# A change to a kernel

A Trainium2 kernel in raw Bass. Each change is traced through the code before it is run; then its result is given, and at the end why.

## The inputs

From the reference program:

~~~python
kernel_name = 'mk_perceiver_d2_seqx_r4_4dc64f'
~~~

The reference program's inputs, by name, type and shape:

~~~text
x: float32 [16, 64, 256]
ctx_1024: float32 [16, 1601, 256]
L0_xattn_Wq: float32 [256, 256]
L0_xattn_bq: float32 [256]
L0_xattn_Wk: float32 [256, 256]
L0_xattn_bk: float32 [256]
L0_xattn_Wv: float32 [256, 256]
L0_xattn_bv: float32 [256]
L0_attn_in_proj_w: float32 [1024, 256]
L0_attn_in_proj_b: float32 [1024]
L0_attn_conv_w: float32 [512, 1, 4]
L0_attn_conv_b: float32 [512]
L0_attn_x_proj_w: float32 [48, 512]
L0_attn_dt_proj_w: float32 [512, 16]
L0_attn_dt_proj_b: float32 [512]
L0_attn_A_log: float32 [512, 16]
L0_attn_D_param: float32 [512]
L0_attn_out_proj_w: float32 [256, 512]
L0_attn_out_proj_b: float32 [256]
L0_ffn_W_fc: float32 [1024, 256]
L0_ffn_W_proj: float32 [256, 1024]
L1_xattn_Wq: float32 [256, 256]
L1_xattn_bq: float32 [256]
L1_xattn_Wk: float32 [256, 256]
L1_xattn_bk: float32 [256]
L1_xattn_Wv: float32 [256, 256]
L1_xattn_bv: float32 [256]
L1_xattn_Wo: float32 [256, 256]
L1_xattn_bo: float32 [256]
L1_attn_Wq: float32 [256, 256]
L1_attn_bq: float32 [256]
L1_attn_Wk: float32 [256, 256]
L1_attn_bk: float32 [256]
L1_attn_Wv: float32 [256, 256]
L1_attn_bv: float32 [256]
L1_attn_Wo: float32 [256, 256]
L1_attn_bo: float32 [256]
L1_attn_Wtq: float32 [2, 256]
L1_attn_btq: float32 [2]
L1_attn_Wfq: float32 [256, 2]
L1_attn_bfq: float32 [256]
L1_ffn_gate_w: float32 [256, 8]
L1_ffn_gate_b: float32 [8]
L1_ffn_w1: float32 [8, 256, 256]
L1_ffn_b1: float32 [8, 256]
L1_ffn_w2: float32 [8, 256, 256]
L1_ffn_b2: float32 [8, 256]
~~~

## The kernel

This version passes the check below. Parts that the changes do not touch are left out, as marked.

~~~python
from contextlib import ExitStack
import numpy as np
import concourse.bass as bass
from concourse import mybir
F32 = mybir.dt.float32
F32R = mybir.dt.float32r
BF16 = mybir.dt.bfloat16
U32 = mybir.dt.uint32
ALU = mybir.AluOpType
ACT = mybir.ActivationFunctionType
AX = mybir.AxisListType
P = 128
B, L, D = 16, 64, 256
LK = 1601
TOK = B * L
TILES = TOK // P
KD = D // P
HALF = 512
EPS = 1e-5
NEG = -3.0e38
ROWS = LK // P
MAIN = ROWS * P
REST = LK - MAIN
SC_W = [min(HALF, LK - c * HALF) for c in range(4)]
DI, DS, DTR, KC = 512, 16, 16, 4
CH = DI // P
FF = 1024
FM = FF // P
H, DH = 16, 16
HG = P // DH
DV = DH + 1
E, TOPK = 8, 2
# ... lines 33 to 44 stand in the diff
def tools(nc, ctx):
    def sb(name, shape, dt=F32):
        return ctx.enter_context(nc.sbuf_tensor(name, shape, dt))
    def ps(name, shape=(P, HALF), dt=F32):
        return ctx.enter_context(nc.psum_tensor(name, list(shape), dt))
    def sem(name):
        return ctx.enter_context(nc.semaphore(name))
    return sb, ps, sem
def col(k, name, i=0):
    a, _ = COLS[name]
    return k.cols[:, a + i:a + i + 1]
def rowvec(k, name):
    return k.rows[:, ROWV[name], :]
def tile_stats(e, k, t):
    pick = (lambda a: a[:, t, :]) if isinstance(t, int) else (lambda a: a[:, bass.ds(t, 1), :].squeeze(1))
    return e.bn_stats(pick(k.stats), pick(k.x))
def load_columns(e, k, i, r):
    e.dma_start(k.cT[r][:, :, :, :], k.ctxT[2 * i:2 * i + 2].rearrange("b (c p) n -> p b c n", p=P)
                ).then_inc(k.s_dT[r], 16)
def load_rows(e, k, i, r):
    e.dma_start(k.cN[r][:, :, :, :], k.ctx[2 * i:2 * i + 2, 0:MAIN, :].rearrange("b (p c) d -> p b c d", c=ROWS)
                ).then_inc(k.s_dN[r], 16)
def load_rest(e, k):
    e.dma_start(k.cR[0:64, :, :], k.ctx[:, MAIN:MAIN + 64, :].rearrange("b p d -> p b d")).then_inc(k.s_dR, 16)
    e.dma_start(k.cR[64:REST, :, :], k.ctx[:, MAIN + 64:LK, :].rearrange("b p d -> p b d")).then_inc(k.s_dR, 16)
NORMED = (range(0, 4), range(4, 7), range(7, 8))
def project_in(e, k, n, dst):
    c, h = n % CH, n // CH % 2
    at = (n // (2 * CH) * CH + c) * P
    for kt in range(KD):
        i = e.matmul(dst, k.w_in[:, kt, at:at + P], k.xT[:, kt, h * HALF:(h + 1) * HALF], start=kt == 0, stop=kt == 1)
    return i
def xb(k, n):
    if n % 4 >= 2:
        return k.xz[:, n % 2, :]
    t = 4 * (n // 4) + 2 * (n % 2)
    return k.xn[:, t:t + 2, :].rearrange("p t d -> p (t d)")
def cross_attention(nc, k, loads):
    scale = 1.0 / float(D) ** 0.5
    with ExitStack() as ctx:
        sb, ps, sem = tools(nc, ctx)
        qT = k.xn[:, :, :].rearrange("p t d -> p (t d)").rearrange("p (c n) -> p c n", c=KD)
# ... lines 87 to 96 left out
        on = sb("on", [P, D])
        onT = sb("onT", [P, KD, P])
        S = ps("S", [P, 4 * HALF])
# ... lines 100 to 137 left out
        bank = [S[:, i * HALF:(i + 1) * HALF] for i in range(4)]
# ... lines 139 to 158 left out
        def _(e):
            e.wait_ge(k.s_const, k.n_ident)
            def turn_first(half):
                for t in range(4 * half, 4 * half + 4):
                    e.wait_ge(s_x0, t + 1)
                    for c in range(KD):
                        i = e.transpose(bank[t // 2][:, (2 * (t % 2) + c) * P:(2 * (t % 2) + c + 1) * P],
                                        prob[half][:, (t % 4) * D + c * P:(t % 4) * D + (c + 1) * P], k.ident[:, :])
                    if t % 2:
                        i.then_inc(s_t0, 1)
            def project(half):
# ... lines 170 to 181 left out
                for t in range(4 * half, 4 * half + 4):
                    for c in range(KD):
                        i = e.matmul(X[:, t:t + 1], qT[:, c, t * P:(t + 1) * P], col(k, "bk0", c),
                                     start=c == 0, stop=c == 1)
                i.then_inc(s_qb, 1)
            def turn(i, g):
                if 4 * i + g >= 2:
                    e.wait_ge(s_te, 4 * i + g - 1)
                for c in groups[g]:
                    j = e.transpose(tps[g % 2][0:n_keys(c), (c % 4) * P:(c % 4 + 1) * P], prob[i % 2][:, keys(c)],
                                    k.ident[:, :])
                j.then_inc(s_tp, 1)
            def scores(i):
# ... lines 195 to 197 left out
                for c, w in enumerate(SC_W):
# ... lines 199 to 215 left out
            def weighted(i):
# ... lines 217 to 219 left out
                for c in range(KD):
                    j = e.transpose(X[:, c * P:(c + 1) * P], on[:, c * P:(c + 1) * P], k.ident[:, :])
# ... lines 222 to 229 left out
            def turn_normed(n):
# ... lines 231 to 236 left out
                for u in range(2):
                    for c in range(KD):
                        j = e.transpose(dst[:, (2 * u + c) * P:(2 * u + c + 1) * P],
                                        k.xn[:, 2 * n + u, c * P:(c + 1) * P], k.ident[:, :])
# ... lines 241 to 282 left out
        def _(e):
            def move(half):
                for n in range(4 * half, 4 * half + 4):
                    part, m, h = pblocks[n]
                    e.wait_ge(s_pp, n + 1)
                    if part == 0:
                        e.activation(qT[:, m, h * HALF:(h + 1) * HALF], tps[n % 2][:, :], ACT.Identity,
                                     bias=col(k, "bq0", m)).then_inc(s_pe, 1)
# ... lines 291 to 343 left out
            e.activation(xb(k, 0), bank[2], ACT.Identity, bias=col(k, "inb", 0)).then_inc(s_xb, 1)
# ... lines 345 to 347 left out
        def _(e):
# ... lines 349 to 369 left out
            e.tensor_tensor(k.x[:, :, :], k.x[:, :, :],
                            rowvec(k, "bv0").unsqueeze(1).to_broadcast([P, TILES, D]), ALU.add)
# ... lines 372 to 429 left out
                    tile_stats(e, k, i - 2).then_inc(s_st, 1)
                if i == TILES:
                    deviations(1)
                if i <= TILES:
                    e.reciprocal(rinv[:, :], total[(i - 1) % 2][:, :]).then_inc(s_ri, 1)
                    e.wait_ge(s_ri, i)
                    e.wait_ge(s_pv, i)
                    if i >= 2:
                        e.wait_ge(s_ot, i - 1)
                    e.tensor_scalar(on[:, :], O[:, 0:D], rinv[:, :], None, ALU.mult).then_inc(s_on, 1)
                if i == TILES - 1:
                    normalise(0)
                if i == TILES:
                    normalise(1)
            deviations(2)
            normalise(2)
UNITS = [(h, cp) for h in range(2) for cp in range(CH // 2)]
STEPS = len(UNITS) * DS
SLOTS = 3
def load_states(e, m, g):
    h = UNITS[2 * g // DS][0]
    n = 2 * g % DS
    rows = m.b_dram[h, n:n + 2, :].rearrange("n t -> (n t)")
    e.dma_start(m.bs[g % SLOTS][:, :, :].rearrange("p n t -> p (n t)"),
                rows.unsqueeze(0).to_broadcast([P, 2 * HALF])).then_inc(m.s_bs[g % SLOTS], 16)
def mamba(nc, k, m, loads):
    with ExitStack() as ctx:
        sb, ps, sem = tools(nc, ctx)
        NB = 3
        Q = 2 * P
        dbu = [sb(f"dbu{i}", [P, 2, HALF]) for i in range(NB)]
        weighed = [sb(f"weighed{i}", [P, 4 * Q]) for i in range(2)]
        acc = [sb(f"yacc{i}", [P, Q]) for i in range(2)]
        ysb = k.xz[:, :, :].rearrange("p i n -> p (i n)")
        CT = sb("CT", [P, TILES, 2 * DS])
        S = [k.xn[:, 4:8, :].rearrange("p t d -> p (t d)")] + [k.w_in[:, i, :] for i in range(2)]
        NS = len(S)
        A = [ps(f"A{i}", [P, 2 * HALF]) for i in range(2)]
        Y = ps("Y", [P, 2 * HALF])
        T = ps("T", [P, 2 * HALF])
        acc4 = [weighed[1][:, r * HALF:(r + 1) * HALF].rearrange("p (b l) -> p b l", l=L) for r in range(2)]
# ... lines 471 to 476 stand in the diff
        s_cv = sem("m_cv")
        s_xe = sem("m_xe")
        s_rz = sem("m_rz")
        s_dl = sem("m_dl")
        s_du = sem("m_du")
        s_dup = sem("m_dup")
        s_dg = sem("m_dg")
        s_z = sem("n_z")
        s_A = sem("n_A")
        s_bu = sem("n_bu")
        s_h = sem("n_h")
        s_t = sem("n_t")
        s_e0 = sem("n_e0")
        s_e1 = sem("n_e1")
        s_q = sem("n_q")
        s_y = sem("n_y")
        s_yf = sem("n_yf")
        s_yc = sem("n_yc")
        s_tt = sem("n_tt")
        s_yg = sem("n_yg")
        s_o = sem("n_o")
        s_xa = sem("n_xa")
        s_vp = sem("n_vp")
        s_vo = sem("n_vo")
        block = ctx.enter_context(nc.Block())
        pe_steps = ([("in", n) for n in range(1, 8)] + [("xj", 0), ("in", 8), ("in", 9), ("dt", 0), ("dt", 1), ("in", 10),
                    ("dt", 2), ("dt", 3), ("in", 11), ("xj", 1), ("in", 12), ("dt", 4), ("dt", 5), ("in", 13), ("dt", 6),
                    ("dt", 7), ("in", 14), ("in", 15), ("CT", 0), ("vo", 0), ("vo", 1)])
        ac_steps = [("xb", 1), ("u", 0), ("xb", 2), ("xb", 3), ("u", 1), ("xb", 4), ("u", 2), ("xb", 5), ("xb", 6), ("u", 3),
                    ("xb", 7), ("u", 4), ("u", 5), ("gate", 0), ("gate", 1), ("u", 6), ("abs", 0), ("abs", 1), ("gate", 2),
                    ("abs", 2), ("abs", 3), ("u", 7), ("gate", 3), ("gate", 4), ("abs", 4), ("abs", 5), ("gate", 5),
                    ("abs", 6), ("abs", 7), ("gate", 6), ("gate", 7), ("exp", 1), ("exp", 0), ("ln", 0), ("ln", 1), ("ln", 2),
                    ("neg", 0), ("CT", 0)]
        pe_at = {step: i + 1 for i, step in enumerate(pe_steps)}
        ac_at = {step: i + 1 for i, step in enumerate(ac_steps)}
        halves = [m.delta[:, :, h * HALF:(h + 1) * HALF] for h in range(2)]
        def out(t, n):
            return A[t // 4][:, (t % 4) * D:(t % 4 + n) * D]
        def landed(s):
            return m.s_bs[(s // 2) % SLOTS], 16 * (s // 2 // SLOTS + 1)
        def half(a, u):
# ... lines 518 to 523 left out
        def c_of(s, q):
            return CT[:, 4 * UNITS[s // DS][0] + q, DS + s % DS:DS + s % DS + 1]
        def turned(s):
            u, n = divmod(s, DS)
            return (u - 1, (n - 4) // 2) if u and n in (4, 6) else None
        @block.sync
        def _(e):
            loads(e)
            e.wait_ge(s_xe, 2)
            e.dma_start(m.b_dram.rearrange("h n t -> n h t"), m.bc[32:32 + DS, :].rearrange("n (h t) -> n h t", h=2)
# ... lines 534 to 541 left out
        def _(e):
            def add_parts(c):
                e.wait_ge(s_fa, ac_at["ln", 2])
# ... lines 545 to 553 left out
            for s in range(STEPS):
# ... lines 555 to 560 left out
                if s % DS == 0:
                    u = s // DS
# ... lines 563 to 571 left out
                e.tensor_tensor(dbu[s % NB][:, :, :], half(m.du, s // DS), row, ALU.mult).then_inc(s_bu, 1)
        @block.scalar
        def _(e):
            by_batch = lambda a: a.rearrange("p (b l) -> p b l", l=L)[:, :, 1:L]
            def gate_part(n):
                c, h = n % CH, n // CH
                e.wait_ge(s_fp, pe_at["in", 8 + n])
                e.activation(m.sres[:, c, h * HALF:(h + 1) * HALF], zp[n % 4], ACT.Silu,
                             bias=col(k, "inb", CH + c)).then_inc(s_fa, 1)
            def keep_block(n):
                e.wait_ge(s_fp, pe_at["in", n])
                if n >= 6:
                    e.wait_ge(s_cv, 4 * (n - 4) + 4)
                e.activation(xb(k, n), zp[n % 4], ACT.Identity, bias=col(k, "inb", n % CH)).then_inc(s_fa, 1)
            def silu_u(n):
                c, h = n % CH, n // CH
                e.wait_ge(s_cv, 4 * n + 4)
                e.activation(m.u[:, c, h * HALF:(h + 1) * HALF].rearrange("p (b l) -> p b l", l=L),
                             acc4[n % 2][:, :, :], ACT.Silu).then_inc(s_fa, 1)
            def absolute(n):
                e.wait_ge(s_fp, pe_at["dt", n])
                e.activation(halves[n // CH][:, n % CH, :], dq[n % 2], ACT.Abs, bias=col(k, "dtb", n % CH)
                             ).then_inc(s_fa, 1)
# ... lines 595 to 625 left out
            e.wait_ge(s_rz, 2 * CH)
            e.wait_ge(s_fa, ac_at["abs", 7])
            a0, aw = COLS["alog"]
            e.activation(expA[:, :], k.cols[:, a0:a0 + aw], ACT.Exp).then_inc(s_fa, 1)
            e.activation(m.delta[:, :, :], m.delta[:, :, :], ACT.Exp, scale=-1.0).then_inc(s_fa, 1)
            e.wait_ge(s_fa, ac_at["exp", 0])
            for part in (halves[0][:, 0:2, :], halves[0][:, 2:4, :], halves[1]):
                e.activation(part, part, ACT.Ln, bias=1.0).then_inc(s_fa, 1)
            e.mul(m.negA[:, :, :].rearrange("p c n -> p (c n)"), expA[:, :], -1.0).then_inc(s_fa, 1)
            e.wait_ge(s_fa, ac_at["neg", 0])
            def decays(s):
                (h, cp), n = UNITS[s // DS], s % DS
                if s in (0, DS):
                    e.wait_ge(s_dl, 2 * (s // DS + 1))
                if s in (2 * DS, 3 * DS):
                    e.wait_ge(s_dup, 4 * (s // DS - 1))
                if s >= 2:
                    e.wait_ge(s_h, s - 1)
                for j in range(2):
                    c = 2 * cp + j
                    i = e.activation(by_batch(A[s % 2][:, j * HALF:(j + 1) * HALF]),
                                     by_batch(m.delta[:, c, h * HALF:(h + 1) * HALF]), ACT.Exp,
                                     scale=m.negA[:, c, n:n + 1])
                i.then_inc(s_A, 1)
            def weigh(s, b):
                e.wait_ge(s_t, 2 * s + b + 1)
                if s >= 2:
                    e.wait_ge(s_y, 2 * (s - 2) + b + 1)
                for q in (2 * b, 2 * b + 1):
                    if q < 3 or not on_dve(s):
                        i = e.activation(weighed[s % 2][:, q * Q:(q + 1) * Q], T[:, q * Q:(q + 1) * Q], ACT.Copy,
                                         scale=c_of(s, q))
                i.then_inc((s_e0, s_e1)[b], 1)
            def keep_sum(u, b):
                e.wait_ge(s_y, 2 * ((u + 1) * DS - 1) + b + 1)
                if b:
                    e.wait_ge(s_yf, u + 1)
                if u:
                    e.wait_ge(s_tt, 2 * u)
                w = slice(0, 2 * Q) if b == 0 else slice(2 * Q, 3 * Q)
                e.activation(ysb[:, w], Y[:, w], ACT.Copy).then_inc(s_yc, 1)
            e.wait_ge(s_z, 2)
# ... lines 668 to 673 stand in the diff
            for s in range(STEPS):
                if s + 2 < STEPS:
                    decays(s + 2)
                weigh(s, 1)
                u = s // DS - 1
                first = u >= 0 and s % DS == 0
                if first:
                    keep_sum(u, 0)
                weigh(s, 0)
                if first:
                    keep_sum(u, 1)
            for b in range(2):
                keep_sum(len(UNITS) - 1, b)
            e.wait_ge(s_vp, 3)
            e.activation(k.sd2[:, 0:2], k.veps2[:, 0:2], ACT.Sqrt)
        @block.vector
        def _(e):
            def convolve(n):
                c, r = n % CH, n % 2
                x = xb(k, n).rearrange("p (b l) -> p b l", l=L)
                if n:
                    e.wait_ge(s_fa, ac_at["xb", n])
                if n >= 2:
                    e.wait_ge(s_fa, ac_at["u", n - 2])
                for j in range(KC):
                    tap = col(k, "convw", c * KC + KC - 1 - j)
                    if j == 0:
                        e.tensor_scalar(acc4[r][:, :, :], x, tap, col(k, "convb", c), ALU.mult, ALU.add).then_inc(s_cv, 1)
                    else:
                        e.wait_ge(s_cv, 4 * n + j)
                        e.scalar_tensor_tensor(acc4[r][:, :, j:L], x[:, :, 0:L - j], tap, acc4[r][:, :, j:L],
                                               ALU.mult, ALU.add).then_inc(s_cv, 1)
            def keep_rows(h):
                hs = slice(h * HALF, (h + 1) * HALF)
                e.wait_ge(s_fp, pe_at["xj", h])
                e.tensor_copy(dtr[:, hs], xq[h][0:DTR, :])
                e.tensor_copy(m.bc[32:64, hs], xq[h][32:64, :]).then_inc(s_xe, 1)
            def positive(n):
                e.wait_ge(s_fp, pe_at["dt", n])
                e.wait_ge(s_fa, ac_at["abs", n])
                e.tensor_scalar(m.du[:, n % CH, n // CH * HALF:(n // CH + 1) * HALF], dq[n % 2],
                                col(k, "dtb", n % CH), 0.0, ALU.add, ALU.max).then_inc(s_rz, 1)
            def add_parts(c):
                e.wait_ge(s_fa, ac_at["ln", c // 2])
                hs = slice(0, HALF)
                e.tensor_tensor(m.delta[:, c, hs], m.delta[:, c, hs], m.du[:, c, hs], ALU.add).then_inc(s_dl, 1)
            for n in range(6):
                convolve(n)
            keep_rows(0)
            convolve(6)
            positive(0)
            positive(1)
            convolve(7)
            positive(2)
            positive(3)
            keep_rows(1)
            for c in range(CH):
                i = e.tensor_scalar(m.diagD[:, c, :], k.ident[:, :], col(k, "dpar", c), None, ALU.mult)
            i.then_inc(s_dg, 1)
            for n in range(CH, 2 * CH):
                positive(n)
            e.wait_ge(k.s_rows, 16)
            e.tensor_tensor(k.x[:, :, :], k.x[:, :, :],
                            rowvec(k, "outb").unsqueeze(1).to_broadcast([P, TILES, D]), ALU.add)
            e.wait_ge(s_fa, ac_at["abs", 7])
            e.wait_ge(s_rz, 2 * CH)
            e.wait_ge(s_xe, 2)
# ... lines 741 to 749 stand in the diff
                e.wait_ge(s_dl, c + 1)
                e.tensor_tensor(m.du[:, c, 0:HALF], m.delta[:, c, 0:HALF], m.u[:, c, 0:HALF], ALU.mult).then_inc(s_du, 1)
            for c in range(2, CH):
                add_parts(c)
            e.wait_ge(s_z, 2)
            def scan(s):
                e.wait_ge(s_A, s + 1)
                e.wait_ge(s_bu, s + 1)
                if s >= NS:
                    e.wait_ge(s_t, 2 * (s - NS) + 2)
                e.tensor_tensor_scan(S[s % NS], A[s % 2][:, :], dbu[s % NB][:, :, :].rearrange("p c n -> p (c n)"),
                                     0.0, ALU.mult, ALU.add).then_inc(s_h, 1)
            def weigh(s):
                u, n = divmod(s, DS)
                e.wait_ge(s_fa, ac_at["CT", 0])
                e.wait_ge(s_t, 2 * s + 2)
                e.wait_ge(s_e1, s + 1)
                src = T[:, 3 * Q:4 * Q]
                if n == 0:
                    i = e.tensor_scalar(acc[u % 2][:, :], src, c_of(s, 3), None, ALU.mult)
                else:
                    e.wait_ge(s_q, dve_before(s))
                    i = e.scalar_tensor_tensor(acc[u % 2][:, :], src, c_of(s, 3), acc[u % 2][:, :], ALU.mult, ALU.add)
                i.then_inc(s_q, 1)
            def close(u):
                last = (u + 1) * DS
                e.wait_ge(s_q, dve_before(last))
                e.wait_ge(s_y, 2 * last)
                if u:
                    e.wait_ge(s_tt, 2 * u)
                e.tensor_tensor(ysb[:, 3 * Q:4 * Q], acc[u % 2][:, :], Y[:, 3 * Q:4 * Q], ALU.add).then_inc(s_yf, 1)
            def gate(u, j):
                e.wait_ge(s_tt, 2 * u + j + 1)
                b = j if u == len(UNITS) - 1 else 0
                g = half(m.sres, u)[:, j, :]
                h, cp = UNITS[u]
                dst = k.gated[:, 2 * cp + j, :] if h else g
                e.tensor_tensor(dst, T[:, b * HALF:(b + 1) * HALF], g, ALU.mult).then_inc(s_yg, 1)
            scan(0)
            for s in range(STEPS):
                if s + 1 < STEPS:
# ... lines 791 to 793 left out
                if s and s % DS == 0:
                    close(s // DS - 1)
# ... lines 796 to 817 left out
        def _(e):
# ... lines 819 to 827 left out
            def turn(s, b):
                if b == 0:
# ... lines 830 to 834 left out
                    if s == 0:
                        e.wait_ge(s_fa, ac_at["CT", 0])
                        e.wait_ge(s_vo, 2)
# ... lines 838 to 840 left out
                for q in (2 * b, 2 * b + 1):
                    for j in range(2):
                        i = e.transpose(T[:, q * Q + j * P:q * Q + (j + 1) * P],
                                        S[s % NS][:, j * HALF + q * P:j * HALF + (q + 1) * P], k.ident[:, :])
                i.then_inc(s_t, 1)
            def add(s, b):
                u = s // DS
                if s % DS == 0 and u:
# ... lines 849 to 851 left out
                e.matmul(Y[:, w], k.ident[:, :], weighed[s % 2][:, w], start=False, stop=True, skip_group_check=True
                         ).then_inc(s_y, 1)
            def turn_sum(u, j):
# ... lines 855 to 857 left out
                for q in range(4):
                    i = e.transpose(T[:, b * HALF + q * P:b * HALF + (q + 1) * P], ysb[:, q * Q + j * P:q * Q + (j + 1) * P],
                                    k.ident[:, :])
                i.then_inc(s_tt, 1)
            def out_proj(t):
                for c in range(CH):
# ... lines 864 to 868 left out
            def project(n):
                if n >= 5:
                    e.wait_ge(s_fa, ac_at[("xb", n - 4) if n < 12 else ("gate", n - 12)])
                project_in(e, k, n, zp[n % 4]).then_inc(s_fp, 1)
            def x_proj(h):
                e.wait_ge(s_fa, ac_at["u", CH * h + CH - 1])
                for c in range(CH):
                    i = e.matmul(xq[h][0:64, :], k.w_xp[:, c, :], m.u[:, c, h * HALF:(h + 1) * HALF],
                                 start=c == 0, stop=c == CH - 1)
                i.then_inc(s_fp, 1)
            def dt_proj(n):
                h, c = n // CH, n % CH
                e.wait_ge(s_xe, h + 1)
                if n >= 2:
                    e.wait_ge(s_fa, ac_at["abs", n - 2])
                    e.wait_ge(s_rz, n - 1)
                e.matmul(dq[n % 2], k.w_dt[:, c * P:(c + 1) * P], dtr[:, h * HALF:(h + 1) * HALF],
                         start=True, stop=True).then_inc(s_fp, 1)
            for n in range(1, 8):
                project(n)
            x_proj(0)
            project(8)
            project(9)
            dt_proj(0)
            dt_proj(1)
            project(10)
            dt_proj(2)
            dt_proj(3)
            project(11)
            x_proj(1)
            project(12)
            dt_proj(4)
            dt_proj(5)
            project(13)
            dt_proj(6)
            dt_proj(7)
            project(14)
            project(15)
            e.wait_ge(s_fa, ac_at["gate", 2 * CH - 1])
            e.wait_ge(s_xe, 2)
            e.wait_ge(s_dg, 1)
            for t in range(TILES):
# ... lines 911 to 926 stand in the diff
                    turn(s, b)
                if s:
                    for b in range(2):
                        add(s - 1, b)
                if turned(s):
                    e.wait_ge(s_e0, s + 1)
                    turn_sum(*turned(s))
            e.wait_ge(s_yg, 2 * (len(UNITS) - 2))
            out_proj(0)
            for b in range(2):
                add(STEPS - 1, b)
            out_proj(1)
            e.wait_ge(s_e1, STEPS)
            e.wait_ge(s_q, dve_before(STEPS))
            for j in range(2):
                turn_sum(len(UNITS) - 1, j)
            for t in range(2, TILES // 2):
                out_proj(t)
QUARTERS = 4
QT = 2 * P
OPS = 14
SPAN = 32
HC = H * SPAN // P
LEAD = 3
def ffn_and_heads(nc, k):
    beta, thr, spikes = 0.9, 1.0, 5
    scale = float(DH) ** -0.5
    with ExitStack() as ctx:
        sb, ps, sem = tools(nc, ctx)
        r_sb = [sb(f"r{i}", [P, 2, QT]) for i in range(2)]
        hT = [sb(f"fhT{i}", [P, FM, QT]) for i in range(2)]
        y = [sb(f"y{i}", [P, 2 * D]) for i in range(2)]
        mem = [sb(f"mem{i}", [P, 2 * D]) for i in range(2)]
        drive, cnt = (k.xz[:, i, :] for i in range(2))
        bvT = sb("bvT", [P, KD, P])
        cvec = sb("cvec", [P, D])
        mv3 = sb("mv3", [P, TILES, 2])
        veps3 = sb("veps3", [P, TILES])
        sd3 = sb("sd3", [P, TILES])
        rstd3 = sb("rstd3", [P, TILES])
        s_d = sem("f_d")
        s_fp = sem("f_pe")
        s_fa = sem("f_act")
# ... lines 970 to 984 left out
        on = sb("hon", [P, D])
# ... lines 986 to 990 left out
        S = [ps(f"hS{i}", [P, 2 * HALF]) for i in range(2)]
        T = [ps(f"hT{i}") for i in range(2)]
# ... lines 993 to 1040 left out
        pe_steps = [("out", 2), ("t2", 0), ("t2", 1), *fc(0), ("t2", 2), ("out", 3), ("cb", 0), ("pr", 0), ("kp", 0), ("vp", 0),
                    ("cb", 1), *fc(1), ("t2", 3), ("pr", 1), *fc(2), ("t3", 0), ("pr", 2), *fc(3), ("t3", 1), ("pr", 3),
                    ("kp", 1), ("vp", 1), ("t3", 2), ("kp", 2), ("vp", 2), ("kp", 3), ("vp", 3), ("t3", 3),
                    ("qp",), ("row",), ("qk", 0), ("sum",), ("qk", 1), ("sumsq",), ("qk", 2), ("qk", 3)]
        ac_steps = [("r2", 1), ("x2", 0), ("x2", 1), ("r2", 2), *sq(0), ("x2", 2), ("cv", 0), ("r2", 3), ("y", 0), ("v", 0),
                    *sq(1), ("x2", 3), ("r3", 0), ("y", 1), *sq(2), ("x3", 0), ("r3", 1), ("y", 2), *sq(3), ("x3", 1),
                    ("r3", 2), ("y", 3), ("v", 1), ("x3", 2), ("v", 2), ("v", 3), ("r3", 3), ("x3", 3),
                    ("nrm",), ("qk", 0), ("qk", 1), ("std",), ("qk", 2), ("qk", 3)]
# ... lines 1049 to 1054 left out
        pe_at, ac_at, ve_at = ({step: i + 1 for i, step in enumerate(steps)} for steps in (pe_steps, ac_steps, ve_steps))
# ... lines 1056 to 1061 left out
        def _(e):
            for p in range(QUARTERS):
                e.wait_ge(s_fa, ac_at["v", p])
# ... lines 1065 to 1070 left out
        def _(e):
# ... lines 1072 to 1074 left out
            done = lambda ins, *name: mark(ins, pe_at, "pe", s_fp, *name)
            ac = lambda *name: e.wait_ge(s_fa, ac_at[name])
            ve = lambda *name: e.wait_ge(s_fv, ve_at[name])
            def out_proj(g):
                bank = normed[g]
                for u in range(2):
                    t = 2 * g + u - HT
                    for c in range(CH):
                        j = e.matmul(bank[:, u * D:(u + 1) * D], k.gated[:, c, t * P:(t + 1) * P], k.w_out[:, c, :],
                                     start=c == 0, stop=c == CH - 1)
                done(j, "out", g)
            def turn_normed2(q):
                ve("xn2", q)
                for u in range(2):
                    for c in range(KD):
                        j = e.transpose(normed[q][:, (2 * u + c) * P:(2 * u + c + 1) * P],
                                        k.xn[:, 2 * q + u, c * P:(c + 1) * P], k.ident[:, :])
                done(j, "t2", q)
            def turn_value_bias():
                ac("x2", 1)
                for c in range(KD):
                    j = e.transpose(X[:, c * P:(c + 1) * P], rowvec(k, "bv4")[:, c * P:(c + 1) * P], k.ident[:, :])
                done(j, "cb", 0)
            def project_value_bias():
                ac("cv", 0)
                for c in range(KD):
                    j = e.matmul(X[:, D:2 * D], bvT[:, c, :], k.w4[3][:, c, :], start=c == 0, stop=c == 1)
# ... lines 1102 to 1135 left out
            def turn_normed3(q):
# ... lines 1137 to 1140 left out
                for t in (2 * q, 2 * q + 1):
                    for c in range(KD):
                        j = e.transpose(T[0][:, (2 * (t % 2) + c) * P:(2 * (t % 2) + c + 1) * P],
                                        k.xn[:, t, c * P:(c + 1) * P], k.ident[:, :])
# ... lines 1145 to 1156 left out
            def turn_rotated(t, part):
# ... lines 1158 to 1167 left out
                for c in range(HC):
                    at = part * H + c * P // SPAN
                    j = e.transpose(T[1][:, c * P:(c + 1) * P],
                                    rot[t % 2][:, at:at + P // SPAN, :].rearrange("p h d -> p (h d)"), k.ident[:, :])
# ... lines 1172 to 1196 left out
            def turn(t, g):
# ... lines 1198 to 1202 left out
                for u in range(4):
                    h = 2 * (4 * g + u)
                    j = e.transpose(T[0][:, u * P:(u + 1) * P], sm[t % 2][:, h:h + 2, :].rearrange("p h n -> p (h n)"),
                                    k.ident[:, :])
# ... lines 1207 to 1220 left out
            def turn_out(t):
# ... lines 1222 to 1227 left out
                for g in range(KD):
                    j = e.transpose(T[1][:, g * P:(g + 1) * P], on[:, g * P:(g + 1) * P], k.ident[:, :])
# ... lines 1230 to 1238 left out
            def turn_normed(n):
# ... lines 1240 to 1244 left out
                for t in (2 * n, 2 * n + 1):
                    for c in range(KD):
                        j = e.transpose(T[1][:, (2 * (t % 2) + c) * P:(2 * (t % 2) + c + 1) * P],
                                        k.xn[:, t, c * P:(c + 1) * P], k.ident[:, :])
# ... lines 1249 to 1272 left out
            def phases():
# ... lines 1274 to 1276 left out
                for t in range(HT):
                    for c in range(KD):
                        j = e.matmul(SUMS[:, 2 * t:2 * t + 2], k.xT[:, c, t * P:(t + 1) * P], k.w5v[:, c, D:D + 2],
                                     start=c == 0, stop=c == 1)
                done(j, "qp")
            def project_phase(n):
# ... lines 1283 to 1285 left out
                elif n >= 2:
                    ac("qk", n - 2)
                for c in range(KD):
                    j = e.matmul(QK[m], k.w5[w][:, c, m * P:(m + 1) * P], k.xT[:, c, 0:HALF], start=c == 0, stop=c == 1)
                done(j, "qk", n)
# ... lines 1291 to 1354 left out
        def _(e):
            done = lambda ins, *name: mark(ins, ac_at, "ac", s_fa, *name)
            pe = lambda *name: e.wait_ge(s_fp, pe_at[name])
# ... lines 1358 to 1366 left out
            def squares(q):
                for n in range(FM // 2):
                    p = q * (FM // 2) + n
                    pe("fc", p)
                    if p >= 2:
                        e.wait_ge(s_fa, ac_at["sq", p - 2])
# ... lines 1373 to 1375 left out
                    e.wait_ge(s_fa, ac_at["re", p])
# ... lines 1377 to 1444 left out
            def move_phase(n):
                w, m = n // 2, n % 2
                pe("qk", n)
                done(e.activation((k.w_in[:, m, 0:HALF], k.kT[:, m, :])[w], QK[m], ACT.Identity,
                                  bias=col(k, ("bq5", "bk5")[w], m)), "qk", n)
# ... lines 1450 to 1456 left out
            done(e.activation(bvT[:, :, :], X[:, 0:D].rearrange("p (c n) -> p c n", c=KD), ACT.Copy), "cv", 0)
# ... lines 1458 to 1499 left out
        def _(e):
# ... lines 1501 to 1505 left out
            e.wait_ge(s_fp, pe_at["out", 3])
# ... lines 1507 to 1540 left out
        def _(e):
            bias = rowvec(k, "bq4").rearrange("p (h d) -> p h d", d=DH)
            e.wait_ge(k.s_w4, k.n_w4)
            pe = lambda *name: e.wait_ge(s_fp, pe_at[name])
            ac = lambda *name: e.wait_ge(s_fa, ac_at[name])
# ... lines 1546 to 1622 left out
            def keys(p):
                pe("kp", p)
                done(e.tensor_tensor(k.qkb[:, 2 * p:2 * p + 2, H:2 * H, :], O[:, :].rearrange("p (u h d) -> p u h d", u=2, d=DH),
                                     rowvec(k, "bk4").rearrange("p (h d) -> p h d", d=DH).unsqueeze(1).to_broadcast(
# ... lines 1627 to 1758 left out
            done(e.tensor_tensor(cvec[:, :], X[:, D:2 * D], rowvec(k, "bo4"), ALU.add), "cvec", 0)
# ... lines 1760 to 1804 left out
def phase_and_experts(nc, k, out):
    scale = 1.0 / float(D) ** 0.5
    n_pairs = float(L * L)
    with ExitStack() as ctx:
# ... lines 1809 to 1882 left out
        pe_steps = [("scores", 0), ("reT", 0), ("v", 0, 0), ("pT", 0), ("v", 0, 1), ("pf", 0, 0), ("pf", 0, 1), ("pv", 0, 0),
                    ("pv", 0, 1), ("qp",), ("qk", 0), ("qk", 1), ("row",), ("qk", 2), ("qk", 3),
                    ("v", 1, 0), ("v", 1, 1), ("sum",), ("scores", 1), ("sumsq",), ("reT", 1),
                    ("pT", 1), ("pf", 1, 0), ("pf", 1, 1), ("pv", 1, 0), ("pv", 1, 1)]
        ac_steps = [("reT", 0), ("exp0", 0), ("exp", 0), ("v", 0, 0), ("pT", 0), ("v", 0, 1), ("qk", 0), ("qk", 1), ("nrm",),
                    ("qk", 2), ("qk", 3), ("v", 1, 0), ("v", 1, 1), ("std",), ("reT", 1), ("exp0", 1), ("exp", 1), ("pT", 1)]
# ... lines 1889 to 1895 left out
        pe_at, ac_at, ve_at = ({step: i + 1 for i, step in enumerate(steps)} for steps in (pe_steps, ac_steps, ve_steps))
# ... lines 1897 to 1920 left out
        def _(e):
            done = lambda ins, *name: mark(ins, pe_at, "pe", s_pe, *name)
            ac = lambda *name: e.wait_ge(s_ac, ac_at[name])
            ve = lambda *name: e.wait_ge(s_ve, ve_at[name])
            def phases():
                ve("masked", 0)
                for t in tiles_of(1):
                    for c in range(KD):
                        i = e.matmul(BK[SUMS][:, 2 * t:2 * t + 2], k.xT[:, c, t * P:(t + 1) * P], k.w5v[:, c, D:D + 2],
                                     start=c == 0, stop=c == 1)
                done(i, "qp")
            def project(n):
                w, m = n // 2, n % 2
                if n >= 2:
                    ac("qk", n - 2)
                for c in range(KD):
                    i = e.matmul(BK[QK[n]][:, :], k.w5[w][:, c, m * P:(m + 1) * P], k.xT[:, c, HALF:TOK], start=c == 0, stop=c == 1)
                done(i, "qk", n)
# ... lines 1939 to 1948 left out
            def scores(h):
                if h:
                    ac("qk", 3)
                    ac("v", 1, 1)
                for u, t in enumerate(tiles_of(h)):
# ... lines 1954 to 1960 left out
            def turn_phases(h):
# ... lines 1962 to 1964 left out
                for u, t in enumerate(tiles_of(h)):
                    i = e.transpose(BK[RE[h]][0:5, u * P:(u + 1) * P], re[:, t, :], k.ident[:, :])
                done(i, "reT", h)
            def values(h, g):
                if h:
                    ac("qk", 2 + g)
                for u in range(2):
                    t = HT * h + 2 * g + u
                    for c in range(KD):
                        i = e.matmul(BK[VB[h][g]][:, u * D:(u + 1) * D], k.xT[:, c, t * P:(t + 1) * P], k.w5v[:, c, 0:D],
                                     start=c == 0, stop=c == 1)
                done(i, "v", h, g)
            def project_phase(h, g):
# ... lines 1978 to 1980 left out
                for u in range(2):
                    t = HT * h + 2 * g + u
                    i = e.matmul(BK[PF[h][g]][:, u * D:(u + 1) * D], reT[:, t * P:(t + 1) * P], k.wfq[:, :], start=True, stop=True)
                done(i, "pf", h, g)
            def turn(h):
# ... lines 1986 to 1988 left out
                for u, t in enumerate(tiles_of(h)):
                    i = e.transpose(BK[PT[h]][:, u * P:(u + 1) * P], pb[:, t, :], k.ident[:, :])
# ... lines 1991 to 2000 left out
            def turn_normed(h, g):
                e.wait_ge(s_xn, HT * h + 2 * g + 2)
                for u in range(2):
                    for c in range(KD):
                        i = e.transpose(BK[XN[h][g]][:, (2 * u + c) * P:(2 * u + c + 1) * P],
                                        k.xn[:, HT * h + 2 * g + u, c * P:(c + 1) * P], k.ident[:, :])
                i.then_inc(s_tp, 1)
            def scores_of_experts(h):
# ... lines 2009 to 2012 left out
                for u, t in enumerate(tiles_of(h)):
# ... lines 2014 to 2017 left out
            def product(dst, hi, lo, w_hi, w_lo, first, last):
                for i, (a, b) in enumerate(((hi, w_hi), (hi, w_lo), (lo, w_hi))):
# ... lines 2020 to 2045 left out
            def turn_shares(h):
# ... lines 2047 to 2051 left out
                for u, t in enumerate(tiles_of(h)):
                    i = e.transpose(BK[CB[h]][0:E, u * P:(u + 1) * P], comb[:, t, :], k.ident[:, :])
# ... lines 2054 to 2137 left out
        def _(e):
            done = lambda ins, *name: mark(ins, ac_at, "ac", s_ac, *name)
            pe = lambda *name: e.wait_ge(s_pe, pe_at[name])
# ... lines 2141 to 2144 left out
            def move(n):
                w, m = n // 2, n % 2
                pe("qk", n)
                dst = (qT[:, m, HALF:TOK], kT[1][:, m, :])[w]
                done(e.activation(dst, BK[QK[n]][:, :], ACT.Identity, bias=col(k, ("bq5", "bk5")[w], m)), "qk", n)
# ... lines 2150 to 2183 left out
            def rectify(n):
                h, x = divmod(n, E)
                for m in range(KD):
# ... lines 2187 to 2191 left out
                    for dst in (hid[m][:, :], h_hi[n % 2][:, m, :]):
                        i = e.activation(dst, HB[m][:, :], ACT.Relu, bias=col(k, "b1", 2 * x + m))
# ... lines 2194 to 2197 left out
            e.activation(warm[:, :], k.ident[:, 0:1], ACT.Exp)
# ... lines 2199 to 2203 left out
            e.activation(warm[:, :], k.ident[:, 0:1], ACT.Sqrt)
# ... lines 2205 to 2257 left out
        def _(e):
            pe = lambda *name: e.wait_ge(s_pe, pe_at[name])
            ac = lambda *name: e.wait_ge(s_ac, ac_at[name])
# ... lines 2261 to 2477 left out
def perceiver(nc, t, out):
    with ExitStack() as ctx:
# ... lines 2480 to 2485 left out
        k.ident = sb("ident", [P, P])
        k.cols = sb("cols", [P, NCOLS])
        k.rows = sb("rows", [P, NROWS, D])
        k.b_dram = nc.dram_tensor("b_rows", (2, DS, HALF), F32, kind="Internal").ap()
# ... lines 2490 to 2498 left out
        k.wfq = sb("wfq", [5, D])
# ... lines 2500 to 2514 left out
        k.s_rows, k.s_const, k.s_w0, k.s_wv = (sem(n) for n in ("s_rows", "s_const", "s_w0", "s_wv"))
# ... lines 2516 to 2520 left out
        k.w_xp = sb("w_xp", [P, CH, 64])
        k.w_dt = sb("w_dt", [DTR, DI])
        k.w_out = sb("w_out", [P, CH, D])
# ... lines 2524 to 2536 left out
        def early_loads(e):
# ... lines 2538 to 2540 left out
            e.dma_start(k.w_xp[:, :, 32:64], t["w_xp"][:, DTR:DTR + 2 * DS].rearrange("(c p) n -> p c n", p=P)
# ... lines 2542 to 2544 left out
            load_vectors(e, 1, NROWS, k.s_rows)
            e.dma_start(k.trig[:, :, :], t["trig"]).then_inc(k.s_w4, 16)
            e.dma_start(k.wfq[1:3, :], t["wfq"]).then_inc(k.s_w5, 16)
            e.dma_start(k.wfq[3:5, :], t["rows"][ROWV["bo5"]:ROWV["bfq"] + 1]).then_inc(k.s_w5, 16)
# ... lines 2549 to 2552 left out
        with nc.Block() as block:
# ... lines 2554 to 2569 left out
            def _(e):
                e.wait_ge(k.s_const, k.n_const)
                e.tensor_scalar(k.masked16[:, :], k.causal[:, :], -NEG, NEG, ALU.mult, ALU.add)
                e.tensor_copy(k.ident16[:, :], k.ident[:, :])
            @block.gpsimd
            def _(e):
# ... lines 2576 to 2585 left out
                chain(e.memset(k.ident[:, :], 0.0))
                keep(k.ident[:, :], ALU.not_equal, 1.0, 0, [[-1, P]], 1)
# ... lines 2588 to 2605 left out
        k.w5v = sb4("w5v", [P, KD, D + 2])
        k.w5 = [k.w5v[:, :, 0:D] if i == 2 else sb4(f"w5{i}", [P, KD, D]) for i in range(4)]
# ... lines 2608 to 2619 left out
        def late_weights(e):
# ... lines 2621 to 2624 left out
            e.dma_start(k.w5v[:, :, D:D + 2], t["wtq"].rearrange("(c p) n -> p c n", p=P)).then_inc(k.s_w5, 16)
            for i in range(4):
                e.dma_start(k.w5[i][:, :, :], t[f"w5{i}"].rearrange("(c p) n -> p c n", p=P)).then_inc(k.s_w5, 16)
# ... lines 2628 to 2632 left out
        k.gated = sb3("gated", [P, CH, HALF])
        with ExitStack() as mctx:
            sb, _, _ = tools(nc, mctx)
            m = Names()
            m.b_dram = k.b_dram
            m.bc = k.xn[0:64, 0:4, :].rearrange("p t d -> p (t d)")
            m.u, m.sres, m.delta, m.du = (sb(n, [P, CH, TOK]) for n in ("u", "sres", "delta", "du"))
            m.diagD = sb("diagD", [P, CH, P])
            m.negA = sb("negA", [P, CH, DS])
            m.bs = [sb(f"bs{i}", [P, 2, HALF]) for i in range(SLOTS)]
            m.s_bs = [sem(f"n_bs{i}") for i in range(SLOTS)]
            mamba(nc, k, m, late_weights)
        with ExitStack() as wctx:
            sb, _, _ = tools(nc, wctx)
            k.qkb = sb("qkb", [P, TILES, 2 * H, DH])
            k.vx = sb("vx", [P, TILES, H, DV])
            k.vs = sb("vs", [P, TILES, H, DV])
            k.s_vs = [sem(f"s_vs{p}") for p in range(2)]
            ffn_and_heads(nc, k)
        ctx3.close()
        with ExitStack() as ectx:
            sb, _, _ = tools(nc, ectx)
            k.w_experts = (t["w1"], t["w2"])
            k.raw = [sb(f"raw_w{r}", [P, KD, D]) for r in range(SLOTS_W)]
            k.w_hi = [sb(f"w_hi{x}", [P, 2, KD, D], F32R) for x in range(E)]
            k.w_lo = [sb(f"w_lo{x}", [P, 2, KD, D], F32R) for x in range(E)]
            k.x_hi, k.x_lo = (sb(n, [P, KD, TOK], F32R) for n in ("x_hi", "x_lo"))
            k.s_w = [sem(f"e_w{i}") for i in range(SLOTS_W)]
            phase_and_experts(nc, k, out)
def rotary():
    half = DH // 2
    inv = (1.0 / 10000.0 ** (np.arange(half, dtype=np.float32) / half)).astype(np.float32)
    ang = np.arange(L, dtype=np.float32)[:, None] * inv[None, :]
    cos, sin = np.cos(ang), np.sin(ang)
    table = np.stack([np.concatenate([cos, cos], 1), np.concatenate([-sin, sin], 1)], 1)
    return np.concatenate([table, table], 0).astype(np.float32)
def layout(inputs):
    a = {n: np.asarray(v) for n, v in inputs.items()}
    T = np.transpose
    cols = [T(a["L0_xattn_bq"].reshape(2, P)), T(a["L0_xattn_bk"].reshape(2, P)),
            T(a["L0_attn_in_proj_b"].reshape(8, P)),
            T(a["L0_attn_conv_w"].reshape(4, P, 4), (1, 0, 2)).reshape(P, 16),
            T(a["L0_attn_conv_b"].reshape(4, P)), T(a["L0_attn_dt_proj_b"].reshape(4, P)),
# ... lines 2676 to 2684 stand in the diff
        "w_in": T(a["L0_attn_in_proj_w"]), "w_xp": T(a["L0_attn_x_proj_w"]),
# ... lines 2686 to 2692 stand in the diff
        "wq0": a["L0_xattn_Wq"], "wk0T": T(a["L0_xattn_Wk"]), "wv0": a["L0_xattn_Wv"],
    }
def kernel(**inputs):
    import concourse.bacc as _bacc
    from concourse.bass_utils import run_bass_kernel_spmd as _run
    nc = _bacc.Bacc("TRN2", target_bir_lowering=False, num_devices=1)
    arrays, args = {}, {}
    for name, v in layout(inputs).items():
        v = np.ascontiguousarray(v)
        arrays[f"in_{name}"] = v
        args[name] = nc.dram_tensor(f"in_{name}", v.shape, mybir.dt.from_np(v.dtype), kind="ExternalInput").ap()
    out = nc.dram_tensor("out_dram", (B, L, D), F32, kind="ExternalOutput").ap()
    perceiver(nc, args, out)
    r = _run(nc, [arrays], core_ids=[0])
    return r.results[0]["out_dram"]
~~~

## The check

Each version is built for the chip and then run in the instruction-level simulator with its race detector on. The run must end, and the outputs must be finite and agree with the reference within bounds. A version can fail by a data race, a semaphore race, a deadlock, NaN or inf, wrong values, a read of memory that it has not written, or a refusal by the build. The simulator fills memory that was never written with NaN and refuses most reads of bytes that still belong to an earlier tile.

## Change 1, to the kernel above

~~~diff
--- before.py
+++ after.py
@@ -33,12 +33,11 @@
 COLS = {}
 _n = 0
 for _name, _w in (("bq0", 2), ("bk0", 2), ("inb", 8), ("convw", 16), ("convb", 4), ("dtb", 4),
-                  ("dpar", 4), ("alog", 64), ("bq5", 2), ("bk5", 2), ("b1", 16),
-                  ("bv5", 2)):
+                  ("dpar", 4), ("alog", 64), ("bq5", 2), ("bk5", 2), ("b1", 16)):
     COLS[_name] = (_n, _w)
     _n += _w
 NCOLS = _n
-ROWV = {n: i for i, n in enumerate(("bv0", "outb", "bq4", "bk4", "bv4", "bo4", "bo5", "bfq"))}
+ROWV = {n: i for i, n in enumerate(("bv0", "outb", "bq4", "bk4", "bv4", "bo4", "bv5", "bo5", "bfq"))}
 NROWS = len(ROWV)
 class Names:
     pass
@@ -471,6 +470,8 @@
         expA = sb("expA", [P, CH * DS])
         dtr = weighed[0][0:DTR, :]
         zp = [a[:, i * HALF:(i + 1) * HALF] for a in (Y, T) for i in range(2)]
+        spare = T[:, TILES * 2 * DS:HALF]
+        vT, bvT = weighed[1][:, 0:HALF], weighed[1][:, HALF:HALF + KD]
         xq, dq = ([a[:, i * HALF:(i + 1) * HALF] for i in range(2)] for a in A)
         s_fp = sem("m_fp")
         s_fa = sem("m_fa")
@@ -668,6 +669,7 @@
             decays(0)
             decays(1)
             e.wait_ge(s_fp, pe_at["CT", 0])
+            e.wait_ge(s_vo, 2)
             e.activation(CT[:, :, :], T[:, 0:TILES * 2 * DS].rearrange("p (t n) -> p t n", n=2 * DS), ACT.Copy
                          ).then_inc(s_fa, 1)
             e.wait_ge(s_fa, ac_at["CT", 0])
@@ -741,9 +743,12 @@
             for r in range(2):
                 e.memset(A[r].rearrange("p (b l) -> p b l", l=L)[:, :, 0], 0.0).then_inc(s_z, 1)
             e.wait_ge(s_fp, pe_at["vo", 0])
+            e.wait_ge(s_fa, ac_at["u", 2 * CH - 1])
+            e.tensor_copy(bvT, spare[:, 0:KD])
+            e.tensor_copy(vT, T[:, HALF:2 * HALF]).then_inc(s_vo, 1)
+            e.wait_ge(s_fp, pe_at["vo", 1])
+            e.tensor_copy(k.wfq[0:1, :], spare[0:1, 0:D])
             e.tensor_copy(k.w5v[:, :, 0:D], T[:, HALF:2 * HALF].rearrange("p (c n) -> p c n", c=KD)).then_inc(s_vo, 1)
-            e.wait_ge(s_fp, pe_at["vo", 1])
-            e.tensor_copy(k.wfq[0:1, :], T[0:1, HALF:HALF + D]).then_inc(s_vo, 1)
             for c in range(2):
                 add_parts(c)
             for c in range(2):
@@ -911,16 +916,23 @@
                 i = e.transpose(T[:, t * 2 * DS:(t + 1) * 2 * DS], m.bc[32:64, t * P:(t + 1) * P], k.ident[32:64, 32:64])
             i.then_inc(s_fp, 1)
             e.wait_ge(k.s_w5, k.n_w5)
-            for j in range(KD):
-                for c in range(KD):
-                    i = e.matmul(T[:, HALF + j * D:HALF + (j + 1) * D], k.w5v[:, c, j * P:(j + 1) * P], k.w5[3][:, c, :],
-                                 start=c == 0, stop=c == 1)
+            e.wait_ge(k.s_rows, 16)
+            for c in range(KD):
+                for j in range(KD):
+                    e.transpose(T[:, HALF + c * D + j * P:HALF + c * D + (j + 1) * P], k.w5v[:, j, c * P:(c + 1) * P],
+                                k.ident[:, :])
+            for c in range(KD):
+                i = e.matmul(spare[:, c:c + 1], rowvec(k, "bv5")[0:1, c * P:(c + 1) * P], k.ident[0:1, 0:1], start=True, stop=True)
             i.then_inc(s_fp, 1)
             for b in range(2):
                 open_sum(0, b)
             e.wait_ge(s_vo, 1)
+            for j in range(KD):
+                for c in range(KD):
+                    e.matmul(T[:, HALF + j * D:HALF + (j + 1) * D], vT[:, c * D + j * P:c * D + (j + 1) * P], k.w5[3][:, c, :],
+                             start=c == 0, stop=c == 1)
             for c in range(KD):
-                i = e.matmul(T[0:1, HALF:HALF + D], col(k, "bv5", c), k.w5[3][:, c, :], start=c == 0, stop=c == 1)
+                i = e.matmul(spare[0:1, 0:D], bvT[:, c:c + 1], k.w5[3][:, c, :], start=c == 0, stop=c == 1)
             i.then_inc(s_fp, 1)
             for s in range(STEPS):
                 for b in range(2):
@@ -2676,9 +2688,9 @@
             T(a["L0_attn_D_param"].reshape(4, P)),
             T(a["L0_attn_A_log"].reshape(4, P, 16), (1, 0, 2)).reshape(P, 64),
             T(a["L1_attn_bq"].reshape(2, P)), T(a["L1_attn_bk"].reshape(2, P)),
-            T(a["L1_ffn_b1"].reshape(16, P)), T(a["L1_attn_bv"].reshape(2, P))]
+            T(a["L1_ffn_b1"].reshape(16, P))]
     rows = [a[n] for n in ("L0_xattn_bv", "L0_attn_out_proj_b", "L1_xattn_bq", "L1_xattn_bk", "L1_xattn_bv",
-                           "L1_xattn_bo", "L1_attn_bo", "L1_attn_bfq")]
+                           "L1_xattn_bo", "L1_attn_bv", "L1_attn_bo", "L1_attn_bfq")]
     return {
         "x": a["x"], "ctx": a["ctx_1024"], "ctxT": T(a["ctx_1024"], (0, 2, 1)),
         "cols": np.concatenate(cols, axis=1), "rows": np.stack(rows),
@@ -2686,7 +2698,7 @@
         "w_dt": T(a["L0_attn_dt_proj_w"]), "w_out": T(a["L0_attn_out_proj_w"]),
         "w_fc": T(a["L0_ffn_W_fc"]), "w_pr": T(a["L0_ffn_W_proj"]),
         **{f"w4{i}": T(a[f"L1_xattn_W{c}"]) for i, c in enumerate("qkvo")}, "trig": rotary(),
-        **{f"w5{i}": T(a[f"L1_attn_W{c}"]) for i, c in enumerate("qk")}, "w52": a["L1_attn_Wv"], "w53": T(a["L1_attn_Wo"]),
+        **{f"w5{i}": T(a[f"L1_attn_W{c}"]) for i, c in enumerate("qkvo")},
         "wtq": T(a["L1_attn_Wtq"]), "wfq": T(a["L1_attn_Wfq"]), "btq": a["L1_attn_btq"],
         "wg": a["L1_ffn_gate_w"], "gateb": a["L1_ffn_gate_b"], "b2": a["L1_ffn_b2"],
         "w1": a["L1_ffn_w1"], "w2": a["L1_ffn_w2"],
~~~

### Trace

1. The hunks, in the diff's order.
 - Tables: `bv5` leaves `COLS` (NCOLS down by 2) and enters `ROWV` at index 6; `bo5` becomes 7, `bfq` 8, NROWS 9.
 - Mamba names: `spare = T[:, 256:512]`; `vT = weighed[1][:, 0:512]`; `bvT = weighed[1][:, 512:514]`.
 - Scalar: an added `e.wait_ge(s_vo, 2)` before the CT copy.
 - Vector: a wait on `("u", 7)`, copies into `bvT` and `vT` with `s_vo` 1, then copies into `wfq[0:1]` and `w5v` with `s_vo` 2.
 - PE: a wait on `s_rows`; four transposes into T's second bank and two K=1 matmuls into `spare`, then `s_fp`; later the product and bias matmuls, then `s_fp`.
 - Layout: cols lose bv, rows gain it, and `w52` becomes `T(Wv)`.

2. Tables against layout. `rows` is listed as xattn bv, out_proj_b, bq, bk, bv, bo, attn bv, attn bo, attn bfq. `ROWV` is bv0, outb, bq4, bk4, bv4, bo4, bv5, bo5, bfq. The order matches entry by entry. The `wfq[3:5]` load takes `t["rows"][ROWV["bo5"]:ROWV["bfq"] + 1]`, now rows 7:9, two rows and the right two. `cols` drops its last block, which is the last entry of `COLS`, so no other offset moves. The only printed use of `col(k, "bv5", c)` is removed. Growth in `rows` is 256 × 4 = 1024 bytes per partition, less 8 bytes in `cols`. Much of the allocation is left out, so the total cannot be formed.

3. Who writes the bv5 row before PE reads it? `load_vectors(e, 1, NROWS, k.s_rows)` covers rows 1 to 8 by its arguments, and its body is left out. PE adds `e.wait_ge(k.s_rows, 16)`, the same value Vector waits for before reading `outb`. The full 16 means the DMA landed, as the Trainium skill's DMA page states. The read follows the wait, so it closes there.

4. Are the transposes the right blocks? `w5v[p, j, n]` is WvT[jP+p, n]. Transposing `w5v[:, j, c*P:(c+1)*P]` gives out[m, p] = Wv[cP+m, jP+p], stored at HALF + cD + jP. For c=0, j=0 that is columns 512:640; c=0, j=1 gives 640:768; c=1, j=1 gives 896:1024. After the copy, `vT[:, c*D + j*P:...]` holds Wv[cP+k, jP+m]. The old stationary operand `w5v[:, c, j*P:...]` held Wv[cP+k, jP+m] with the untransposed load. They are identical, so the product in T[:, HALF + jD ...] is unchanged.

5. The bias. With K=1, stationary `[0:1, c*P:(c+1)*P]` and moving `k.ident[0:1, 0:1]` = 1.0, the output is [128, 1]: bv5[cP+m] in `spare[:, c]`. Both operands start at partition 0. `bvT[:, c:c+1]` then equals the old `col(k, "bv5", c)`. `spare[0:1, 0:D]` spans 256 columns, T columns 256:512, exactly the size of `spare`. All operands are fp32 and outputs stay in one bank.

6. Does a start in `spare` damage the CT transposes in T[:, 0:256], which share that bank? TILES*2*DS = 8·32 = 256, so columns are disjoint. The Trainium skill's PSUM page says `first_mm` clears bits over the 2 KiB bank, not data. The CT values are complete and receive no later accumulation. In the vo 1 phase, j=0 finishes c=0,1 before j=1 starts in the same bank; then the bias group runs in the other bank. No group is open when another starts.

7. Bank collision in T's first bank. Scalar used to read CT once `("CT", 0)` was reached; PE now writes that bank twice after this increment and Vector reads it twice. Does Scalar overlap either? Its read now sits behind `e.wait_ge(s_vo, 2)`. The second `s_vo` increment is on the Vector copy after `pe_at["vo", 1]`, which is PE's last write to `spare`; the `wfq` copy from `spare` is earlier on Vector's strict FIFO queue. PE next writes T in `turn(0, 0)` after `ac_at["CT", 0]` and `s_vo` 2. Reader and writers are separated.

8. Vector against PE. Vector reads `spare` and T's second bank after `vo, 0`. PE meanwhile runs `open_sum(0, b)`, whose body is left out; the accumulator it opens is in Y as `add` uses it. PE then stops at `e.wait_ge(s_vo, 1)`, on the `vT` copy. The `bvT` copy carries no increment but precedes it in the same FIFO; Vector instructions finish in issue order since each next op waits for the pipeline to empty, unless no hold applies. Does that last clause matter here?

9. Refining step 8: the Vector page warns that data passed between Vector instructions without a semaphore can be stale, but `vT` does not read `bvT`. The consumer is PE, behind an increment on a 512-column PSUM copy issued after a two-column one. The two-element copy reads the same PSUM source kind and is far shorter, and the queue is strict FIFO. The same layout of one increment on the second copy serves `dtr` and `m.bc`. No overtaking route is stated by the Trainium skill.

10. `weighed[1]` lifetime. It backs `acc4`: r=0 is columns 0:512, r=1 is 512:1024. Last readers are Scalar's `silu_u(6)` and `silu_u(7)`. Vector waits on `ac_at["u", 7]` (`2 * CH - 1` = 7) before writing, and ordered counts cover u 6. The `abs, 7` wait passed earlier is later in `ac_steps`, so this costs nothing. `dtr` is in `weighed[0]`, untouched. The next writer is Scalar's `weigh(1, b)`, which waits `s_t` ≥ 2+b+1. Those transposes come after the vo 1 matmuls on PE, and matmuls complete in program order, so `vT` and `bvT` are finished with. `weigh(0)` writes the other buffer.

11. `w5v` rewrite. Vector overwrites `w5v[:, :, 0:D]` after `vo, 1`; PE's transposes reading it completed at `vo, 0`. The DMA was awaited by `k.n_w5`. `wfq[0:1]` is disjoint from the loaded rows 1:5 and is read only in a later phase. The later phase sees the product in the same layout as before.

12. Deadlock. Scalar waits for `s_z` 2, then `decays(0)` waits for `s_dl` 2. Vector reaches `add_parts` after both `s_vo` increments. Those need PE `vo, 0` and `vo, 1`, which need gate 7 (before `exp` on Scalar), `s_xe`, `s_dg`, the DMAs, and `s_vo` 1. None waits on the CT copy. Scalar's `decays(1)` has no wait, then `s_vo` 2 is already implied. PE `turn(0, 0)` waits for CT, which then runs. No cycle. Counts: `s_fp` gets CT, vo 0, vo 1, matching `pe_steps`; `s_vo` ends at 2.

13. Weighing. Algebra, index order, PSUM bits, bank sharing and waits all close. The riskiest access is the new `spare` traffic in the bank holding CT, closed by `e.wait_ge(s_vo, 2)` on Scalar. What remains is 1 KiB of space whose total is not visible and bodies left out. The forecast is a pass.

Verdict before the run: it passes the check (chance of passing: 88 in 100).

### Result

The version failed with a data race.

~~~text
PsumBankConflict: PSUM bank conflict (core 0): PE WRITE(T) and the earlier PE WRITE(T) both use PSUM bank 6, partitions 0-31, and nothing orders them: the earlier instruction is PE instruction #592 and engine PE is only synchronized with PE instructions through #584. PSUM collision: two Tensor Engine matmuls from different row tiles (stationary operands at SBUF partitions 32 and 0, tiling mode 32x128) write the same PSUM bank quadrant (partitions 0-127 and 0-127) without ordering. The PE array runs different row tiles of one tiling mode concurrently; on trn2 this is NRT error 1004 (PSUM_COLLISION) at 4 or more fp32 columns per matmul and silently wrong sums at 1-2 columns.
Prior Instruction I-3093 :  PE Matmult out=[dt.float32@T_set+224:[[1024, 128], [1, 32]]] in=[dt.float32@ident_set+4128:[[128, 32], [1, 32]], dt.float32@xn_set+66432:[[2048, 32], [1, 128]]] start_tensor_calc=True stop_tensor_calc=True is_transpose=True tile_size=(32, 128) tile_position=(32, 0)  update:S[m_fp]++1
Current Instruction I-3100 :  PE Matmult out=[dt.float32@T_set+256:[[1024, 128], [1, 1]]] in=[dt.float32@ident_set:[[128, 1], [1, 1]], dt.float32@rows_set+1536:[[2304, 1], [1, 128]]] start_tensor_calc=True stop_tensor_calc=True tile_size=(32, 128) tile_position=(0, 0) 
~~~

## Trying a fix

The message pairs two PE writes of bank 6. The earlier, I-3093 (#592), is the last CT transpose, t = 7, writing `T` columns 224:256 from `m.bc[32:64, ...]`, so it runs on row tile 32. The current one, I-3100, is the added K=1 matmul for c = 0 into `spare`, column 256, from partition 0 of `rows` and `ident`, row tile 0. Both use mode 32x128. PE has waited only on events up to its #584, and queue order does not separate row tiles; disjoint columns do not help. The line that set it off is `e.matmul(spare[:, c:c + 1], ...)`. A repair must make PE wait for CT's completion before this matmul. The existing `s_fp` increment on the last CT transpose supplies it, and a wait placed after the four `w5v` transposes lets those still be issued first.

~~~diff
--- before.py
+++ after.py
@@ -922,4 +922,5 @@
                     e.transpose(T[:, HALF + c * D + j * P:HALF + c * D + (j + 1) * P], k.w5v[:, j, c * P:(c + 1) * P],
                                 k.ident[:, :])
+            e.wait_ge(s_fp, pe_at["CT", 0])
             for c in range(KD):
                 i = e.matmul(spare[:, c:c + 1], rowvec(k, "bv5")[0:1, c * P:(c + 1) * P], k.ident[0:1, 0:1], start=True, stop=True)
~~~

The CT count is reached only when the last CT transpose, and the seven before it on the same row tile, have completed, so the row-tile-0 writes follow all of them. The wait needs only PE work already issued, adds no increment and takes no space, so no deadlock arises. The later bias matmul in `spare` is held by `s_vo` 1. What remains is a second fault in left-out bodies or in the new Vector copies without their own increments; a pass is expected. Chance of passing: 88 in 100.

The patched version passed the check.

The pass confirms that a PE wait for the CT count closes the reported fault, and no second fault showed; the patched version was not run on a chip. The patch cures the fault. The wait holds the two K=1 matmuls, and PE's work behind them, until the CT transposes have completed; the `w5v` transposes are still issued ahead of it, and every part of the change is kept. The try says that a repair must make PE wait, which is too strict: the two columns written in a bank that the CT transposes do not use, or both writes on the same row tile, would also remove the pair that the message names. Neither was run.

## Why change 1 failed

The rule, in the message and on the Trainium skill's PSUM page, is that TensorE writes from different row tiles of one mode may not meet unordered in one bank quadrant. Before the change no other small-K write shared the CT bank ahead of a wait: the products went to T's second bank and their operands took 128 rows.

The wait works because the last CT transpose carries the `s_fp` increment on itself, and engine-attached increments fire on completion. The PSUM page measures such collisions on trn2: error 1004 at 4 or more fp32 columns, silently wrong sums at 1-2. The one-column matmul makes a chip run liable to harm if the two actually overlap; that overlap was not run, and the transposes into the other bank standing between may hide it.

The trace in hindsight. Step 6 went wrong. It asked whether a start in `spare` damages the CT transposes and closed on "columns are disjoint" and on `has_written` bits. Step 5 had noted that "Both operands start at partition 0" without comparing the neighbour, whose operands start at 32. Step 7 took bank collisions only between engines.

Step 13 then counted bank sharing as closed: it named the `spare` traffic beside CT as the riskiest access, but the Scalar wait it cites orders only the reader, not PE's two writes.

Step 10 used program-order completion of matmuls, which the skill states. The rule on row tiles does not touch it, because the product and bias matmuls that read `vT` and `bvT` and the transposes of `turn` all take 128 rows.

Step 8's statement that Vector instructions finish in issue order because each next op waits for the pipeline carries only as far as its own last clause, "unless no hold applies": the skill says an op that is not held starts earlier. Step 9 argues in part from size, which is no ordering; the message does not blame it, and the patched version leaves it unchanged.

To carry over. When a change adds a matmul or transpose that takes only some of the array's rows beside another such one on PE, compare the operands' start partitions and the output banks: when different row tiles of one mode write one bank quadrant, the later write must be ordered after the earlier one has completed, even for disjoint columns.
